# A change to a kernel

A Trainium2 kernel in raw Bass. Each change is traced through the code before it is run; then its result is given, and at the end why.

## The inputs

From the reference program:

~~~python
kernel_name = 'mk_early_fusion_d1_tok_img1024_r4_fbb018'
~~~

The reference program's inputs, by name, type and shape:

~~~text
x: float32 [4, 512, 256, 4]
txt: float32 [4, 512, 256]
L0_tok_weight: float32 [256, 4]
L0_tok_weighted_sum: float32 [256, 256]
L0_attn_w_qkv: float32 [384, 256]
L0_attn_w_proj: float32 [256, 256]
L0_attn_q_gain: float32 [16]
L0_ffn_Wfc_s: float32 [256, 1024]
L0_ffn_bfc_s: float32 [1024]
L0_ffn_Wproj_s: float32 [1024, 256]
L0_ffn_bproj_s: float32 [256]
L0_ffn_Wr: float32 [256, 8]
L0_ffn_Wfc: float32 [8, 256, 1024]
L0_ffn_bfc: float32 [8, 1024]
L0_ffn_Wproj: float32 [8, 1024, 256]
L0_ffn_bproj: float32 [8, 256]
~~~

## The kernel

This version passes the check below. Parts that the changes do not touch are left out, as marked.

~~~python
from contextlib import ExitStack
import numpy as np
import concourse.bass as bass
from concourse import mybir
F32, F16, BF16 = mybir.dt.float32, mybir.dt.float16, mybir.dt.bfloat16
I32, U32 = mybir.dt.int32, mybir.dt.uint32
ALU = mybir.AluOpType
ACT = mybir.ActivationFunctionType
AX = mybir.AxisListType
P = 128
BATCH, SX, ST, D, DP = 4, 512, 512, 256, 4
S = SX + ST
NT = S // P
NTX = SX // P
N = BATCH * S
TT = N // P
NH, NKV, HD = 16, 4, 16
NQK = NH + NKV
QKV = (NH + 2 * NKV) * HD
GRP = 64
NE, TOPK, HID = 8, 2, 1024
FJ = HID // P
KC = D // P
TS = 2 * P
RT = N * TOPK // TS + NE
# ... lines 26 to 28 left out
EARLY = 3
PART = 2048
# ... lines 31 to 34 left out
def attention_steps():
    return [(g, qc, j) for qc in range(2) for g in range(NKV) for j in range(4 * qc + 4)]
STEPS = attention_steps()
NS = len(STEPS)
NS0 = 4 * NKV
# ... lines 40 to 69 stand in the diff
    def begin(self, b):
        for r in self.n:
            start, per = (sum(bank_of(*s) == r for s in x) for x in (NO_BEFORE, WHOLE))
            self.n[r] = (b - 1) * per + start
    def add(self, name, t):
# ... lines 75 to 79 left out
def build(nc, x, txt, tok_w, tok_ws, w_qkv, w_proj, q_gain, Wfc_s, bfc_s, Wproj_s, bproj_s, Wr,
          Wfc, bfc, Wproj, bproj, c_ident, c_rope, c_mask, c_tri, c_tok, c_start, c_iota, c_base, out):
    ctx = ExitStack()
    def sb(name, shape, dt):
        return ctx.enter_context(nc.sbuf_tensor(name, shape, dt))
    def sem(name):
        return ctx.enter_context(nc.semaphore(name))
    fs_d = nc.dram_tensor("fs_d", (N, 2 * D), F16).ap()
    h2_d = nc.dram_tensor("h2_d", (N, D), F32).ap()
    slot_d = nc.dram_tensor("slot_d", (NE * N, 1), I32).ap()
# ... lines 90 to 93 left out
    def carve(nbytes):
        a = carved[0]
        carved[0] += nbytes // 2
        assert carved[0] <= (NE + 1) * EW
        return wts[:, a:a + nbytes // 2]
# ... lines 99 to 110 left out
    ro = carve(HT * NQK * HD * 4).bitcast(F32).rearrange("p (t h d) -> p t h d", t=HT, h=NQK)
    rtmp = hl_a.rearrange("p t d -> p (t d)")[:, 0:HT * NQK * HD].bitcast(F32).rearrange("p (t h d) -> p t h d", t=HT, h=NQK)
    qkv = carve(HT * QKV * 4).bitcast(F32).rearrange("p (t c) -> p t c", t=HT)
    assert carved[0] <= (NE + 1) * EW - 3 * 1024
# ... lines 115 to 120 stand in the diff
    x_sb = work[:, 4096:6144].rearrange("p (u c) -> p u c", u=2)
    xT = work[:, 6144:8192].rearrange("p (u k s) -> p u k s", u=2, k=8)
    a32 = work[:, 8192:9216].rearrange("p (t d) -> p t d", t=HT)
    w2 = work[:, 9216:11264].rearrange("p (k o) -> p k o", k=8)
# ... lines 125 to 131 left out
    stage = sb("stage", [P, 2, 1024], F32)
    yo = stage[:, 0].rearrange("p (u h d) -> p u h d", u=2, h=2)
    hb = stage[:, 1].rearrange("p (u h d) -> p u h d", u=2, h=2)
# ... lines 135 to 179 stand in the diff
        return ps[:, k, :].bitcast(F16)
    def tmp(off, n, dt):
        size = 4 if dt == F32 else 2
        a = wts[:, EARLY * EW + 16384 + off // 2:EARLY * EW + 16384 + off // 2 + n * size // 2]
        return a.bitcast(dt) if dt != F16 else a
    NW = 5
# ... lines 186 to 192 left out
    wtern = tmp(25600, NW * D, BF16)
    ws_in = tmp(28160, 2 * D, F32).rearrange("p (r c) -> p r c", r=2)
    w_bc = tmp(30208, D * DP, F32).rearrange("p (o d) -> p o d", d=DP)
    bfc_in = tmp(34304, P, F32)
    wr_in = tmp(34816, KC * NE, F32).rearrange("p (c e) -> p c e", c=KC)
# ... lines 198 to 203 stand in the diff
    gnthr = tmp(35968, 20, F32)
    wsT = tmp(36096, 2 * D, F32).rearrange("p (c o) -> p c o", c=2)
    consts = sem("consts_landed")
    zeroed = sem("presets_done")
    prep = sem("dve_setup_step")
    prep_ps = sem("setup_transposes")
    x_in = [sem("x_landed0"), sem("x_landed1")]
    txt_in = sem("txt_landed")
    filled = {r: sem(f"bank{r}_filled") for r in (6, 7)}
    taken = {r: sem(f"bank{r}_taken") for r in (6, 7)}
    a_norm, c_rms, c_norm = sem("a_norm_step"), sem("c_rms_step"), sem("c_norm_step")
    a_std, c_rms_std, c_std = sem("a_norm_std"), sem("c_rms_std"), sem("c_norm_std")
# ... lines 216 to 229 stand in the diff
    X_in = [sem("routed_x_landed0"), sem("routed_x_landed1")]
    Xs_in = [sem("shared_x_landed0"), sem("shared_x_landed1")]
    fT_ps, fT_sb, f_h, f_g, f_hi, f_lo, f_y, f_yo = (
        sem("ffn_x_transposed"), sem("ffn_xT_copied"), sem("hidden_ps"), sem("gelu_done"),
        sem("gelu_hi"), sem("gelu_lo"), sem("ffn_y_ps"), sem("ffn_y_ready"))
    comb = sem("combine_step")
    passed = sem("wait_passed")
    yo_out = [sem("y_stored0"), sem("y_stored1")]
    yg_in = [sem("routed_rows_landed0"), sem("routed_rows_landed1")]
    hb_in = [sem("h2_landed0"), sem("h2_landed1")]
# ... lines 240 to 243 left out
    def split_dst(e, q, part):
        a = e * EW + (0 if q < 2 else 2 * PART) + part * PART + (q % 2) * 1024
        return wts[:, a:a + 1024]
# ... lines 247 to 273 stand in the diff
        return copy(kT[64:128, 1, 2 * n:2 * n + 2, cols], src[64:128])
    def ends_group(m):
        return STEPS[m][2] == 4 * STEPS[m][1] + 3
# ... lines 277 to 279 left out
    const_loads = [
# ... lines 281 to 292 left out
    def _(sp):
        for dst, src in const_loads:
            sp.dma_start(dst, src).then_inc(consts, 16)
# ... lines 296 to 298 left out
        def load_txt(bt):
            sp.dma_start(h_sb[:, NTX:, :], txt[bass.ds(bt, 1)].rearrange("a (t p) d -> p (a t) d", p=P)
                         ).then_inc(txt_in, 16)
        fills = Fills()
# ... lines 303 to 309 stand in the diff
                    sp.wait_ge(taken[6], fills.n[6] + 1)
                    load_txt(b)
                if name == "c_norm_apply":
                    rows = bass.ds(bs * S + half * HT * P, HT * P)
                    sp.wait_ge(c_norm, L_STEPS * hh + L_STEPS)
                    sp.dma_start(fs_d[rows, :].rearrange("(t p) c -> p t c", p=P), hl_c).then_inc(stored, 16)
                    sp.dma_start(h2_d[rows, :].rearrange("(t p) c -> p t c", p=P),
                                 y_sb[:, HT * half:HT * half + HT, :]).then_inc(stored, 16)
                fills.add(name, t)
        def batch(b, before=True, after=True):
            if before:
                fills.begin(b)
            if after:
                if before:
# ... lines 324 to 335 stand in the diff
            batch(b)
        batch(BATCH - 1, after=False)
        def load_late(e):
            for q in range(4):
                dst = wts[:].rearrange("p (n s c) -> p n s c", s=2, c=PART)[:, 2 * e + q // 2, :,
                                                                           (q % 2) * 1024:(q % 2 + 1) * 1024]
                sp.dma_start(dst, wl_d[e - EARLY, q]).then_inc(late_in, 16)
        sp.wait_ge(w_out, 32 * 4 * (NE + 1 - EARLY))
# ... lines 344 to 346 left out
        beside(0, BATCH, LAST_HALF, more=False)
# ... lines 348 to 354 left out
        sp.wait_ge(texp_rdy, 2)
        sp.wait_ge(scat, 16 * 2 * TT)
        def load_tokens(t, which):
# ... lines 358 to 367 stand in the diff
            sp.dma_start(ys_d[bass.ds(t * TS, TS), :].rearrange("(p h) d -> p h d", h=2), yo[:, s]
                         ).then_inc(yo_out[s], 16)
        with sp.Fori(0, RT // 2 - 1) as i:
            for s in range(2):
                store_routed(i, s)
        def load_x(i, s):
            t = 2 * i + s
            sp.wait_ge(fT_ps, t - 1)
# ... lines 376 to 398 left out
        for s in range(2):
            sp.wait_ge(yo_out[s], 16 * (RT + FT) // 2)
    @block.gpsimd
    def _(pool):
        pool.memset(kT, 0.0).then_inc(zeroed, 1)
# ... lines 404 to 416 stand in the diff
            dst = stage[:, n % 2, :]
            if q >= 2:
                dst = dst.rearrange("p (j d) -> p j d", j=4)
            pool.dma_start(dst, chunk_src(e, q)).then_inc(w_in[n % 2], 16)
# ... lines 421 to 423 left out
        for n, (e, q) in enumerate(chunks):
# ... lines 425 to 430 left out
            if late:
                pool.wait_ge(w_out, 32 * late)
# ... lines 433 to 436 left out
            if e >= EARLY:
                for part in range(2):
                    pool.dma_start(wl_d[e - EARLY, q, :, part, :], split[:, part, :]).then_inc(w_out, 16)
# ... lines 440 to 446 stand in the diff
            pool.tensor_copy(scat_idx[:], posi[:, bass.ds(HT * hh, HT), :].rearrange("p t k -> p (t k)")).then_inc(scat_cp, 1)
            pool.tensor_copy(scat_tok[:], tok_id[:, bass.ds(HT * hh, HT)]).then_inc(scat_cp, 1)
            pool.wait_ge(scat_cp, 2 * hh + 2)
            pool.sem_inc(passed, 1)
# ... lines 451 to 455 left out
            pool.wait_ge(scat, 16 * 2 * HT * (hh + 1))
            pool.sem_inc(passed, 1)
        def gather(i, s):
# ... lines 459 to 466 stand in the diff
            for h in range(2):
# ... lines 468 to 482 stand in the diff
        def gather_pair(i, s):
            t = 2 * i + s
            if not (isinstance(t, int) and t < RT + 2):
# ... lines 486 to 489 left out
            pool.sem_inc(passed, 1)
# ... lines 491 to 498 left out
        with pool.Fori(RT // 2 + 1, (RT + FT) // 2) as i:
            gather_pair(i, 0)
            gather_pair(i, 1)
# ... lines 502 to 507 stand in the diff
                bs, half, hh = half_of(part, b, name)
                r = bank_of(name, t)
# ... lines 510 to 520 stand in the diff
                elif name == "a_turn":
                    act.copy(nT_a.rearrange("p u c s -> p u (c s)"), parts_of(r)).then_inc(taken[r], 1)
                elif name == "a_qkv":
                    if t == 0 and not (isinstance(hh, int) and hh == 0):
                        act.wait_ge(v_done, hh)
                    act.copy(qkv[:, t, :], ps[:, r, 0:QKV]).then_inc(taken[r], 1)
                elif name == "a_squares":
                    act.wait_ge(qk_step, QK_STEPS * hh + 2)
                    act.activation(qstd, ss, ACT.Sqrt, bias=eps[:, 1:2], scale=1.0 / HD).then_inc(qk_std, 1)
                elif name == "a_q" and own:
                    act.copy(qT[:, 2 * t:2 * t + 2, half * 512:half * 512 + 512], parts_of(r)).then_inc(taken[r], 1)
                elif name == "a_k" and own:
                    copy_keys(act.copy, t, half, parts_of(r)).then_inc(taken[r], 1)
                elif name == "c_rms":
                    act.wait_ge(c_rms, R_STEPS * hh + 2 * HT + 2)
                    act.activation(std_c[:], mv_c[:, :, 1], ACT.Sqrt, bias=eps[:, 1:2]).then_inc(c_rms_std, 1)
                elif name == "c_norm":
                    act.wait_ge(c_norm, L_STEPS * hh + 2 * HT)
                    act.activation(std_c[:], mv_c[:, :, 1], ACT.Sqrt, bias=eps[:, 0:1]).then_inc(c_std, 1)
                elif name in ("c_turn", "c_turn2"):
                    act.copy(nT_c.rearrange("p u c s -> p u (c s)"), parts_of(r)).then_inc(taken[r], 1)
                elif name == "c_logits":
                    act.mul(lg[:, 2 * t:2 * t + 2, :].rearrange("p t e -> p (t e)"),
                            ps[:, r, 0:4 * NE], 1.0 / WS).then_inc(taken[r], 1)
                fills.add(name, t)
        def batch(b, before=True, after=True):
            if before:
                fills.begin(b)
            for m, (g, qc, j) in enumerate(STEPS):
                w = min(512, 512 * (qc + 1) - P * j)
                for u in (2 * m, 2 * m + 1):
                    act.wait_ge(s_ps, NU * b + u + 1)
                    if m >= 2:
# ... lines 554 to 563 stand in the diff
        batch(BATCH - 1, after=False)
        beside(0, BATCH, LAST_HALF)
        act.wait_ge(top, SLOT_STEPS * 2 * BATCH)
        act.activation(small[:, 1, :], top_diff[:], ACT.Exp).then_inc(rt_act, 1)
        act.wait_ge(texp_rdy, 2)
        def gelu(i, s, shared):
# ... lines 570 to 574 left out
            for v in range(UJ):
# ... lines 576 to 578 left out
                for a in range(2):
                    j = 2 * v + a
                    ins = act.activation(G32[:, j, :], ps[:, v, a * TS:(a + 1) * TS], ACT.Gelu_apprx_tanh,
# ... lines 582 to 592 left out
    def _(dve):
        done = [0]
        def step(ins):
            done[0] += 1
# ... lines 597 to 605 stand in the diff
        step(dve.scalar_tensor_tensor(wabs, wbf, -1.0, wbf, ALU.mult, ALU.max))
        grouped = lambda a: a.rearrange("p (g c) -> p g c", c=GRP)
        spread = lambda a: a.rearrange("p (g c) -> p g c", c=1).broadcast_to([P, 20, GRP])
# ... lines 609 to 617 left out
        step(dve.tensor_tensor(wqq, wpos, wbf, ALU.subtract))
        step(dve.tensor_tensor(wtern, wbf, wqq, ALU.add))
        step(dve.tensor_scalar(wr_s, wr_in, WS, None, ALU.mult))
# ... lines 621 to 635 stand in the diff
                dve.bn_stats(st[:, t, :], src[:, t, :]).then_inc(done, 1)
            dve.wait_ge(done, base + HT)
            dve.sem_inc(passed, 1)
            for t in range(HT):
                dve.bn_aggr(mv[:, t, :], st[:, t, :]).then_inc(done, 1)
            if mean_square:
                dve.wait_ge(done, base + 2 * HT)
                dve.tensor_tensor(m2[:], mv[:, :, 0], mv[:, :, 0], ALU.mult).then_inc(done, 1)
                dve.wait_ge(done, base + 2 * HT + 1)
                dve.tensor_tensor(mv[:, :, 1], mv[:, :, 1], m2[:], ALU.add).then_inc(done, 1)
        def apply_norm(n, done, src, mv, std, rstd, hl, centre=True):
            dve.reciprocal(rstd[:], std[:]).then_inc(done, 1)
            dve.wait_ge(done, n + 1)
            for t in range(HT):
                if centre:
                    ins = dve.tensor_scalar(a32[:, t, :], src[:, t, :], mv[:, t, 0:1], rstd[:, t:t + 1],
                                            ALU.subtract, ALU.mult)
                else:
                    ins = dve.tensor_scalar(a32[:, t, :], src[:, t, :], rstd[:, t:t + 1], None, ALU.mult)
# ... lines 655 to 663 left out
        def beside(part, b, todo):
            for name, t in todo:
                bs, half, hh = half_of(part, b, name)
# ... lines 667 to 669 left out
                def qk(ins):
                    count[0] += 1
                    ins.then_inc(qk_step, 1)
# ... lines 673 to 684 stand in the diff
                elif name == "a_norm_apply":
                    dve.wait_ge(a_std, hh + 1)
                    apply_norm(A_STEPS * hh + 2 * HT, a_norm, h_sb[:, tiles, :], mv_a, std_a, rstd_a, hl_a)
                elif name == "a_squares":
                    count[0] = 0
                    dve.wait_ge(taken[7], fills.n[7])
# ... lines 691 to 742 left out
                elif name == "c_project":
                    two = slice(HT * half + 2 * t, HT * half + 2 * t + 2)
                    dve.tensor_tensor(y_sb[:, two, :], h_sb[:, two, :], ps[:, r, :].rearrange("p (t d) -> p t d", t=2),
                                      ALU.add).then_inc(taken[r], 1)
                elif name == "c_norm":
                    dve.wait_ge(taken[6], fills.n[6])
                    statistics(L_STEPS * hh, c_norm, y_sb[:, tiles, :], st_c, mv_c)
                elif name == "c_norm_apply":
                    dve.wait_ge(c_std, hh + 1)
                    apply_norm(L_STEPS * hh + 2 * HT, c_norm, y_sb[:, tiles, :], mv_c, std_c, rstd_c, hl_c)
# ... lines 753 to 759 stand in the diff
                        dve.max(tops[:, u, :], lsum[:, u, :]).then_inc(top, 1)
                    dve.wait_ge(top, now + 5)
                    dve.sem_inc(passed, 1)
                    for u in range(HT):
                        dve.max_index(topi[:, u, :], tops[:, u, :], lsum[:, u, :]).then_inc(top, 1)
# ... lines 765 to 793 stand in the diff
        def batch(b, before=True, after=True):
            if before:
                fills.begin(b)
            def take_sums(m, gi):
# ... lines 798 to 800 left out
                dve.tensor_copy(oT[:, gi % 2, :], ps[:, 4 + gi % 2, :]).then_inc(o_sb, 1)
            def divide(gi):
                qc, g = gi // NKV, gi % NKV
# ... lines 804 to 809 left out
                dve.tensor_tensor(
                    y_sb[:, 4 * qc:4 * qc + 4, 64 * g:64 * g + 64].rearrange("p t (h d) -> p t h d", h=4),
                    o[:, :, :, 0:HD], rec[:].rearrange("p t (h a) -> p t h a", a=1).broadcast_to([P, 4, 4, HD]),
                    ALU.mult).then_inc(y_done, 1)
            for m in range(NS + 2):
                if m >= 2 and ends_group(m - 2):
                    divide(group_of(m - 2))
                if 1 <= m <= NS and ends_group(m - 1):
# ... lines 818 to 833 stand in the diff
            k[0] += 1
            ins.then_inc(rt, 1)
# ... lines 836 to 841 left out
        route(dve.tensor_tensor_scan(small[:, 7, 0:NE], small[:, 6, 0:NE], small[:, 6, 0:NE], 0.0,
                                     ALU.add, ALU.bypass))
        route(dve.tensor_tensor(tge, starts[:].rearrange("p (t a) -> p t a", a=1).broadcast_to([P, RT, NE]),
# ... lines 845 to 857 stand in the diff
                                ALU.is_ge))
        route(dve.tensor_tensor(row_ge, row_ge, small[:, 8, 0:NE - 1].rearrange("p (a e) -> p a e", a=1)
# ... lines 860 to 866 stand in the diff
        route(dve.tensor_tensor(gate[:, 1, :], gate[:, 0, :], small[:, 1, :], ALU.mult))
        dve.wait_ge(texp_rdy, 2)
# ... lines 869 to 929 left out
        ffn_step(END - 1, 0, shared=True, last=1)
        ffn_step(END - 1, 1, shared=True, last=1)
# ... lines 932 to 951 stand in the diff
                bs, half, hh = half_of(part, b, name)
                r = bank_of(name, t)
# ... lines 954 to 968 stand in the diff
                elif name in ("a_turn", "c_turn", "c_turn2"):
                    src = hl_a if name == "a_turn" else hl_c
                    if t == 0:
                        if name == "a_turn":
                            pe.wait_ge(a_norm, A_STEPS * hh + A_STEPS)
                        elif name == "c_turn":
                            pe.wait_ge(c_rms, R_STEPS * hh + R_STEPS)
                        else:
                            pe.wait_ge(c_norm, L_STEPS * hh + L_STEPS)
                    for u in range(2):
                        for q in range(4):
                            ins = pe.transpose(parts_of(r)[:, u, q * P:(q + 1) * P],
                                               src[:, 2 * t + u, q * P:(q + 1) * P], identh[:])
                elif name == "a_qkv":
                    for q in range(4):
                        ins = pe.matmul(ps[:, r, 0:QKV], nT_a[:, t % 2, q, :], wq_t[:, q % 2, :], start=q == 0, stop=q == 3)
                elif name in ("c_project", "c_logits"):
                    width, weights = (D, wp_t) if name == "c_project" else (2 * NE, wr16)
                    for u in range(2):
                        for q in range(4):
                            ins = pe.matmul(ps[:, r, u * width:(u + 1) * width], nT_c[:, u, q, :], weights[:, q % 2, :],
                                            start=q == 0, stop=q == 3)
                elif name == "c_slots":
                    pe.wait_ge(top, SLOT_STEPS * hh + TOP_STEPS)
# ... lines 993 to 999 stand in the diff
                        pe.wait_ge(qk_step, QK_STEPS * hh + QK_STEPS)
                    for u in range(2):
                        for tile in range(HT):
                            h0 = 2 * (2 * t + u)
                            ins = pe.transpose(parts_of(r)[:, u, tile * P:(tile + 1) * P],
                                               qp[:, tile, h0:h0 + 2, :].rearrange("p h c -> p (h c)"), identh[:])
                elif name == "a_k":
                    for u in range(2):
                        for tile in range(HT):
                            ins = pe.transpose(parts_of(r)[:, u, tile * P:(tile + 1) * P], kp[:, tile, 2 * t + u, :],
# ... lines 1010 to 1013 left out
        def batch(b, before=True, after=True):
# ... lines 1015 to 1023 left out
            def scores(m):
                g, qc, j = STEPS[m]
# ... lines 1026 to 1037 left out
            def values(m):
                g, qc, j = STEPS[m]
# ... lines 1040 to 1044 left out
                for h in range(4):
                    ins = pe.matmul(ps[32 * h:32 * h + 32, 4 + gi % 2, off:off + w], vx[:, j, g, :],
# ... lines 1047 to 1049 left out
            def turn_sums(gi):
                pe.wait_ge(o_sb, NG * b + gi + 1)
                for t in range(4):
                    ins = pe.transpose(ps[:, 4 + gi % 2, t * P:(t + 1) * P], oT[:, gi % 2, t * P:(t + 1) * P], ident[:])
                ins.then_inc(oT_ps, 1)
            half_ready(0)
            for m in range(NS + 2):
# ... lines 1057 to 1060 left out
                if m >= 2 and ends_group(m - 2):
                    turn_sums(group_of(m - 2))
                if 1 <= m <= NS:
# ... lines 1064 to 1072 stand in the diff
            batch(b)
        batch(BATCH - 1, after=False)
        beside(0, BATCH, LAST_HALF)
        pe.wait_ge(texp_rdy, 2)
        pe.wait_ge(w_step, 3 * 4 * EARLY)
        pe.wait_ge(late_in, 16 * 4 * (NE + 1 - EARLY))
        HALF, END = RT // 2, (RT + FT) // 2
        def turn(i, s, shared=False):
# ... lines 1081 to 1087 left out
            for h in range(2):
                for q in range(4):
                    ins = pe.transpose(bank16(6 + s)[:, q * TS + h * P:q * TS + (h + 1) * P],
# ... lines 1091 to 1179 left out
~~~

## The check

Each version is built for the chip and then run in the instruction-level simulator with its race detector on. The run must end, and the outputs must be finite and agree with the reference within bounds. A version can fail by a data race, a semaphore race, a deadlock, NaN or inf, wrong values, a read of memory that it has not written, or a refusal by the build. The simulator fills memory that was never written with NaN and refuses most reads of bytes that still belong to an earlier tile.

## Change 1, to the kernel above

~~~diff
--- before.py
+++ after.py
@@ -40,30 +40,35 @@
 NU = 2 * NS
 NG = 2 * NKV
 HT = NT // 2
-FINISH = [[("c_rms", 0)], [("c_rms_apply", 0)], [("c_turn", 0)], [("c_project", 0)], [("c_turn", 1)],
-          [("c_project", 1)]]
-MIX = [s for t in range(HT) for s in ([("a_x_low", t), ("a_x_high", t)], [("a_mix", t)])]
-TAIL = [[("c_norm", 0), ("a_norm", 0)], [("c_norm_apply", 0), ("a_norm_apply", 0)],
-        [("c_turn2", 0), ("a_turn", 0)], [("c_logits", 0), ("a_qkv", 0)], [("c_turn2", 1), ("a_qkv", 1)],
-        [("c_logits", 1), ("a_turn", 1)], [("c_top2", 0), ("a_qkv", 2)], [("c_slots", 0), ("a_qkv", 3)],
-        [("a_squares", 0)], [("a_scale", 0)], [("a_rotary", 0)], [("a_pack_q", 0)], [("a_pack_k", 0)],
-        [("a_q", 0), ("a_q", 1)], [("a_q", 2), ("a_q", 3)]]
+FINISH = [[("c_turn", 0)], [("c_project", 0)], [("c_turn", 1)], [("c_project", 1)]]
+NORMS = [[("c_norm", 0), ("a_norm", 0)], [("c_norm_apply", 0), ("a_norm_apply", 0)]]
+PRODUCTS = [[("c_turn2", 0), ("a_turn", 0)], [("c_logits", 0), ("a_qkv", 0)], [("c_turn2", 1), ("a_qkv", 1)],
+            [("c_logits", 1), ("a_turn", 1)], [("c_top2", 0), ("a_qkv", 2)], [("c_slots", 0), ("a_qkv", 3)]]
+CHAIN = [[("a_squares", 0)], [("a_scale", 0)], [("a_rotary", 0)], [("a_pack_q", 0)], [("a_pack_k", 0)]]
+QUERIES = [[("a_q", 0), ("a_q", 1)], [("a_q", 2), ("a_q", 3)]]
 KEYS = [("a_k", 0), ("a_k", 1), ("a_v", 0)]
-SLOTS = [FINISH + TAIL + [KEYS], [[]] + FINISH + MIX + TAIL]
-SPARE = {"c_turn": 6, "c_project": 6, "c_turn2": 6, "c_logits": 6, "c_slots": 6, "a_x_high": 6,
-         "a_x_low": 7, "a_mix": 7, "a_turn": 7, "a_qkv": 7}
+def mixing(t):
+    return [[("m_x_low", t), ("m_x_high", t)], [("m_mix", t)]]
+SLOTS = [[[("c_rms", 0)], [("c_rms_apply", 0)] ] + mixing(0) + FINISH
+         + NORMS[:1] + mixing(1)[:1] + NORMS[1:] + mixing(1)[1:] + PRODUCTS
+         + CHAIN[:1] + mixing(2)[:1] + CHAIN[1:3] + mixing(2)[1:] + CHAIN[3:] + QUERIES + [KEYS],
+         [[], [("c_rms", 0)], [("c_rms_apply", 0)]] + mixing(3) + FINISH + NORMS + PRODUCTS + CHAIN + QUERIES]
+SPARE = {"c_turn": 6, "c_project": 6, "c_turn2": 6, "c_logits": 6, "c_slots": 6, "m_x_high": 6,
+         "m_x_low": 7, "m_mix": 7, "a_turn": 7, "a_qkv": 7}
 def bank_of(name, t):
     return 6 + t % 2 if name in ("a_q", "a_k") else SPARE.get(name)
 def stages(part, m, before=True, after=True):
     slots, steps = SLOTS[part], (NS0, NS - NS0)[part]
     chosen = [s for slot in slots[m * len(slots) // steps:(m + 1) * len(slots) // steps] for s in slot]
-    return [s for s in chosen if (before or s[0][0] != "c") and (after or s[0][0] != "a")]
+    absent = ("" if before or part == 1 else "c") + ("" if after else "m" if part == 0 else "am")
+    return [s for s in chosen if s[0][0] not in absent]
 def all_stages(part, before=True, after=True):
     return [s for m in range((NS0, NS - NS0)[part]) for s in stages(part, m, before, after)]
-FIRST_HALF = [s for slot in MIX + TAIL for s in slot if s[0][0] == "a"] + KEYS
-LAST_HALF = [s for slot in FINISH + TAIL for s in slot if s[0][0] == "c"]
+FIRST_MIX = [s for t in range(HT) for slot in mixing(t) for s in slot]
+FIRST_HALF = [s for slot in NORMS + PRODUCTS + CHAIN + QUERIES for s in slot if s[0][0] == "a"] + KEYS
+LAST_HALF = [s for slot in SLOTS[0] for s in slot if s[0][0] == "c"]
 WHOLE = all_stages(0) + all_stages(1) + KEYS
-NO_BEFORE = FIRST_HALF + all_stages(0, before=False) + all_stages(1) + KEYS
+NO_BEFORE = FIRST_MIX + FIRST_HALF + all_stages(0, before=False) + all_stages(1) + KEYS
 class Fills:
     def __init__(self):
         self.n = {6: 0, 7: 0}
@@ -115,6 +120,13 @@
     carved[0] = max(carved[0], NE * EW)
     nT_c = carve(2 * 512 * 2).rearrange("p (u c s) -> p u c s", u=2, c=4)
     hl_c = carve(HT * 2 * D * 2).rearrange("p (t d) -> p t d", t=HT)
+    lg = carve(HT * 2 * NE * 4).bitcast(F32).rearrange("p (t e) -> p t e", t=HT)
+    lsum, tops, pos = (carve(HT * NE * 4).bitcast(F32).rearrange("p (t e) -> p t e", t=HT) for _ in range(3))
+    topi = carve(HT * NE * 4).bitcast(U32).rearrange("p (t e) -> p t e", t=HT)
+    tri, ones_h = carve(P * 2), carve(P * 2)
+    member = carve(HT * NE * 2).rearrange("p (t e) -> p t e", t=HT)
+    topf, posf = (carve(2 * HT * 4).bitcast(F32).rearrange("p (k t) -> p k t", k=2) for _ in range(2))
+    chosen, pos_of = (carve(2 * HT * NE * 4).bitcast(F32).rearrange("p (k t e) -> p k t e", k=2, t=HT) for _ in range(2))
     work = sb("work", [P, 11264], F32)
     h_sb = work[:, 0:2048].rearrange("p (t d) -> p t d", t=NT)
     y_sb = work[:, 2048:4096].rearrange("p (t d) -> p t d", t=NT)
@@ -135,45 +147,35 @@
     split = sb("split", [P, 2, 1024], F16)
     ident = sb("ident", [P, P], F32)
     identh = sb("identh", [P, P], F16)
-    identb = sb("identb", [P, P], BF16)
     mask = sb("mask", [P, P], F16)
     wp_t = sb("wp_t", [P, KC, D], BF16)
     gain = sb("gain", [P, NH], F32)
     wr16 = sb("wr16", [P, KC, 2 * NE], F16)
     bfc_t = sb("bfc_t", [P, (NE + 1) * FJ], F32)
-    lg = sb("lg", [P, HT, 2 * NE], F32)
-    lsum, tops = (sb(n, [P, HT, NE], F32) for n in ("lsum", "tops"))
-    topi = sb("topi", [P, HT, NE], U32)
-    topf = sb("topf", [P, 2, HT], F32)
-    chosen = sb("chosen", [P, 2, HT, NE], F32)
-    member = sb("member", [P, HT, NE], F16)
-    pos = sb("pos", [P, HT, NE], F32)
-    pos_of = sb("pos_of", [P, 2, HT, NE], F32)
-    posf = sb("posf", [P, 2, HT], F32)
     next_slot = sb("next_slot", [P, NE], F32)
     base_slot = sb("base_slot", [P, NE], F32)
     top_diff = sb("top_diff", [P, TT], F32)
-    zeros = sb("zeros", [P, P], I32)
     scat_idx = sb("scat_idx", [P, 2 * HT], I32)
     scat_tok = sb("scat_tok", [P, HT], I32)
     eps = sb("eps", [P, 2], F32)
+    mixed = sb("mixed", [P, NTX, D], F32)
     st_a, st_c = (sb(n, [P, HT, 6], F32) for n in ("st_a", "st_c"))
     mv_a, mv_c = (sb(n, [P, HT, 2], F32) for n in ("mv_a", "mv_c"))
     std_a, std_c = (sb(n, [P, HT], F32) for n in ("std_a", "std_c"))
     rstd_a, rstd_c = (sb(n, [P, HT], F32) for n in ("rstd_a", "rstd_c"))
     m2 = sb("m2", [P, HT], F32)
     rec = sb("rec", [P, 4, 4], F32)
-    tri = sb("tri", [P, P], F16)
-    ones_h = sb("ones_h", [P, P], F16)
     tok_id = sb("tok_id", [P, TT], I32)
     starts = sb("starts", [P, RT], F32)
     iota8 = sb("iota8", [P, NE], F32)
-    gate = sb("gate", [P, 2, TT], F32)
+    late_small = work[:, 8192 + (NE + 1) * D:]
+    gate = late_small[:, 0:2 * TT].rearrange("p (k t) -> p k t", k=2)
+    late_int = late_small[:, 2 * TT:].bitcast(I32)
+    row = late_int[:, 0:2 * TT].rearrange("p (t k) -> p t k", k=2)
+    texp = late_int[:, 64:64 + RT]
+    tstart = late_int[:, 128:128 + RT]
+    slot = late_int[:, 192:192 + 2 * RT]
     posi = sb("posi", [P, TT, 2], I32)
-    row = sb("row", [P, TT, 2], I32)
-    texp = sb("texp", [P, RT], I32)
-    tstart = sb("tstart", [P, RT], I32)
-    slot = sb("slot", [P, 2 * RT], I32)
     idxc = sb("idxc", [P, 2, 4], I32)
     ps = ctx.enter_context(nc.psum_tensor("ps", [P, 8, 512], F32))
     def bank16(k):
@@ -198,6 +200,7 @@
     wr_s = tmp(34944, KC * NE, F32).rearrange("p (c e) -> p c e", c=KC)
     tri_in = tmp(35072, P, F32)
     mask_in = tmp(38144, P, F32)
+    identb = tmp(38656, P, BF16)
     gsum = tmp(35584, 20, F32)
     gscale = tmp(35712, 20, BF16)
     gthr = tmp(35840, 20, F32)
@@ -216,14 +219,14 @@
     qk_step, qk_std, v_done = sem("qk_step"), sem("qk_std"), sem("values_placed")
     s_ps, e_done, pv = sem("scores_ps"), sem("exp_done"), sem("pv_done")
     o_sb, oT_ps, rec_d, y_done = sem("o_copied"), sem("o_transposed"), sem("den_recip"), sem("y_done")
-    stored = sem("tokens_stored")
+    stored, h_mixed = sem("tokens_stored"), sem("mixed_x_in_h")
     w_in = [sem("stage_landed0"), sem("stage_landed1")]
     w_step, w_out, w_early = sem("weight_step"), sem("late_split_stored"), sem("early_weights_ready")
     late_in = sem("late_weights_landed")
     bp_in, slot0 = sem("bproj_landed"), sem("slot_table_cleared")
     rt, rt_act = sem("route_step"), sem("route_exp")
     scat, slots_known, scat_cp = sem("slots_scattered"), sem("slots_known"), sem("scatter_operands")
-    slot_in = [sem("first_tokens_landed"), sem("tokens_landed")]
+    slot_in = [sem("tokens_landed0"), sem("tokens_landed1"), sem("tokens_landed2")]
     texp_rdy = sem("tile_table_ready")
     top = sem("top2_step")
     ic = sem("index_column")
@@ -247,27 +250,29 @@
     def tiles_of(i, s, d):
         n = s + d
         return i + n // 2, n % 2
-    small = work[:, 2048:2560].rearrange("p (n c) -> p n c", n=16)
-    smalli = work[:, 2560:2624].bitcast(I32)
+    small = work[:, 4096:4608].rearrange("p (n c) -> p n c", n=16)
+    smalli = work[:, 4608:4672].bitcast(I32)
     row_s = split[:].rearrange("p a b -> p (a b)").bitcast(F32)
     row_ge = row_s[:, 0:2 * TT * (NE - 1)].rearrange("p (t e) -> p t e", e=NE - 1)
     row_f, row_skip = row_s[:, 512:512 + 2 * TT], row_s[:, 640:640 + 2 * TT]
-    tcount = work[:, 2624:2624 + RT]
-    tskip = work[:, 2688:2688 + RT]
-    tge = work[:, 2752:2752 + RT * NE].rearrange("p (t e) -> p t e", e=NE)
-    tgs = work[:, 3072:3072 + RT * NE].rearrange("p (t e) -> p t e", e=NE)
-    FIRST = 4
-    PREP_TERN, PREP_ALL = 20, 20 + 4 + 8
+    tcount = work[:, 4672:4672 + RT]
+    tskip = work[:, 4736:4736 + RT]
+    tge = work[:, 4800:4800 + RT * NE].rearrange("p (t e) -> p t e", e=NE)
+    tgs = work[:, 5120:5120 + RT * NE].rearrange("p (t e) -> p t e", e=NE)
+    LOADS = [0, 2, 8, RT]
+    PREP_MIX, PREP_TERN, PREP_ALL = 9, 30, 32
     def parts_of(r):
         return bank16(r).rearrange("p (u c) -> p u c", u=2)
     def half_of(part, b, name):
+        if name[0] == "m":
+            return b + 1, 0, 2 * b + 2
         if name[0] == "c":
             return (b - 1, 1, 2 * b - 1) if part == 0 else (b, 0, 2 * b)
         return (b, 1, 2 * b + 1) if part == 0 else (b + 1, 0, 2 * b + 2)
     def act_takes(name, t):
         if name in ("a_q", "a_k"):
             return t % 2 == 1
-        return name in ("a_x_low", "a_mix", "a_turn", "a_qkv", "c_turn", "c_turn2", "c_logits")
+        return name in ("m_x_low", "m_x_high", "m_mix", "a_turn", "a_qkv", "c_turn", "c_turn2", "c_logits")
     def copy_keys(copy, n, half, src):
         cols = slice(half * 512, half * 512 + 512)
         copy(kT[0:64, 0, 2 * n:2 * n + 2, cols], src[0:64])
@@ -303,7 +308,7 @@
         def beside(part, b, todo, more=True):
             for name, t in todo:
                 bs, half, hh = half_of(part, b, name)
-                if name == "a_x_high" and t < 2:
+                if name == "m_x_high" and t < 2:
                     sp.wait_ge(filled[6], fills.n[6] + 1)
                     load_x_tile(bs, t + 2)
                 if name == "c_project" and t == 1 and half == 1 and more:
@@ -324,12 +329,12 @@
                     sp.wait_ge(filled[6], fills.n[6])
                 load_x_tile(b + 1, 0)
                 load_x_tile(b + 1, 1)
-            beside(0, b, all_stages(0, before=before))
-            beside(1, b, all_stages(1, after=after))
+            beside(0, b, all_stages(0, before, after))
+            beside(1, b, all_stages(1, before, after))
         load_x_tile(0, 0)
         load_x_tile(0, 1)
         load_txt(0)
-        beside(1, -1, FIRST_HALF)
+        beside(1, -1, FIRST_MIX + FIRST_HALF)
         sp.wait_ge(filled[6], fills.n[6])
         batch(0, before=False)
         with sp.Fori(1, BATCH - 1) as b:
@@ -358,10 +363,9 @@
             first_slot = sp.value_load(tstart[0:1, bass.ds(t, 1)], min_val=0, max_val=NE * N - TS)
             sp.dma_start(slot[:, bass.ds(2 * t, 2)], slot_d[bass.ds(first_slot, TS), :]
                          .rearrange("(p h) a -> p (h a)", h=2)).then_inc(slot_in[which], 16)
-        with sp.Fori(0, FIRST) as t:
-            load_tokens(t, 0)
-        with sp.Fori(FIRST, RT) as t:
-            load_tokens(t, 1)
+        for run in range(3):
+            with sp.Fori(LOADS[run], LOADS[run + 1]) as t:
+                load_tokens(t, run)
         def store_routed(i, s):
             t = 2 * i + s
             sp.wait_ge(f_yo, t + 1)
@@ -404,13 +408,13 @@
         pool.memset(vx, 0.0).then_inc(zeroed, 1)
         pool.memset(eps[:, 0:1], EPS_LN).then_inc(zeroed, 1)
         pool.memset(eps[:, 1:2], EPS_RMS).then_inc(zeroed, 1)
-        pool.memset(ones_h[:], 1.0).then_inc(zeroed, 1)
-        pool.memset(zeros[:], 0).then_inc(zeroed, 1)
+        pool.memset(ones_h, 1.0).then_inc(zeroed, 1)
+        zeros = mixed[:, 0, :].bitcast(I32)
+        pool.memset(zeros, 0).then_inc(zeroed, 1)
         pool.wait_ge(zeroed, 6)
         pool.memset(vx[:, :, :, HD:HD + 1], 1.0).then_inc(zeroed, 1)
-        for r in range(NE * N // (P * P)):
-            pool.dma_start(slot_d[r * P * P:(r + 1) * P * P, :].rearrange("(p t) a -> p (t a)", p=P), zeros[:]
-                           ).then_inc(slot0, 16)
+        assert NE * N == P * D
+        pool.dma_start(slot_d.rearrange("(p t) a -> p (t a)", p=P), zeros).then_inc(slot0, 16)
         chunks = [(e, q) for e in range(NE + 1) for q in range(4)]
         def load(n):
             e, q = chunks[n]
@@ -440,7 +444,7 @@
                 late += 1
             if n + 2 < len(chunks):
                 load(n + 2)
-        pool.wait_ge(slot0, 16 * (NE * N // (P * P)))
+        pool.wait_ge(slot0, 16)
         with pool.Fori(0, 2 * BATCH) as hh:
             pool.wait_ge(slots_known, hh + 1)
             pool.sem_inc(passed, 1)
@@ -459,8 +463,6 @@
             t = 2 * i + s
             if not (isinstance(t, int) and t < 2):
                 pool.wait_ge(fT_ps, t - 1)
-            if isinstance(t, int) and t < 2:
-                pool.wait_ge(slot_in[0], 16 * FIRST)
             pool.tensor_copy(idxc[:, s, 0:2], slot[:, bass.ds(2 * t, 2)]).then_inc(ic, 1)
             pool.wait_ge(ic, t + 1)
             pool.sem_inc(passed, 1)
@@ -468,15 +470,15 @@
                 pool.indirect_dma_start(
                     out=X[:, s, h, :], out_offset=None, in_=fs_d,
                     in_offset=bass.IndirectOffsetOnAxis(ap=idxc[:, s, h:h + 1], axis=0)).then_inc(X_in[s], 16)
-        gather(0, 0)
-        gather(0, 1)
-        with pool.Fori(1, FIRST // 2) as i:
-            gather(i, 0)
-            gather(i, 1)
-        pool.wait_ge(slot_in[1], 16 * (RT - FIRST))
-        with pool.Fori(FIRST // 2, RT // 2) as i:
-            gather(i, 0)
-            gather(i, 1)
+        for run in range(3):
+            pool.wait_ge(slot_in[run], 16 * (LOADS[run + 1] - LOADS[run]))
+            if run == 0:
+                gather(0, 0)
+                gather(0, 1)
+            else:
+                with pool.Fori(LOADS[run] // 2, LOADS[run + 1] // 2) as i:
+                    gather(i, 0)
+                    gather(i, 1)
         for s in range(2):
             pool.wait_ge(yo_out[s], 16 * (RT // 2))
         pool.wait_ge(texp_rdy, 3)
@@ -502,6 +504,7 @@
     @block.scalar
     def _(act):
         act.wait_ge(zeroed, 7)
+        act.wait_ge(slot0, 16)
         fills = Fills()
         def beside(part, b, todo):
             for name, t in todo:
@@ -510,11 +513,12 @@
                 own = act_takes(name, t)
                 if own:
                     act.wait_ge(filled[r], fills.n[r] + 1)
-                if name == "a_x_low":
-                    act.copy(xT[:, t % 2, 0:4, :], ps[:, r, :].rearrange("p (k s) -> p k s", k=4)
+                if name in ("m_x_low", "m_x_high"):
+                    k0 = 0 if name == "m_x_low" else 4
+                    act.copy(xT[:, t % 2, k0:k0 + 4, :], ps[:, r, :].rearrange("p (k s) -> p k s", k=4)
                              ).then_inc(taken[r], 1)
-                elif name == "a_mix":
-                    act.copy(h_sb[:, t, :], ps[:, r, 0:D]).then_inc(taken[r], 1)
+                elif name == "m_mix":
+                    act.copy(mixed[:, t, :], ps[:, r, 0:D]).then_inc(taken[r], 1)
                 elif name == "a_norm":
                     act.wait_ge(a_norm, A_STEPS * hh + 2 * HT)
                     act.activation(std_a[:], mv_a[:, :, 1], ACT.Sqrt, bias=eps[:, 0:1]).then_inc(a_std, 1)
@@ -554,10 +558,10 @@
                         act.wait_ge(pv, NS * b + m - 1)
                     act.activation(pbuf[:, u % 4, :, 0:w], ps[:, 2 * (u % 2):2 * (u % 2) + 2, 0:w], ACT.Exp,
                                    scale=HD ** -0.5).then_inc(e_done, 1)
-                beside(qc, b, stages(qc, m - NS0 * qc, before or qc == 1, after or qc == 0))
+                beside(qc, b, stages(qc, m - NS0 * qc, before, after))
             if after:
                 beside(1, b, KEYS)
-        beside(1, -1, FIRST_HALF)
+        beside(1, -1, FIRST_MIX + FIRST_HALF)
         batch(0, before=False)
         with act.Fori(1, BATCH - 1) as b:
             batch(b)
@@ -597,9 +601,16 @@
             ins.then_inc(prep, 1)
             dve.wait_ge(prep, done[0])
         dve.wait_ge(consts, 16 * len(const_loads))
+        dve.wait_ge(prep_ps, 1)
+        step(dve.tensor_copy(wsT, ps[:, 2, :].rearrange("p (c o) -> p c o", c=2)))
+        for d in range(DP):
+            for c in range(KC):
+                step(dve.tensor_tensor(w2[:, 2 * d + c, :], wsT[:, c, :], w_bc[:, :, d], ALU.mult))
+        assert done[0] == PREP_MIX
+        step(dve.tensor_copy(bfc_t[:], ps[:, 3, 0:(NE + 1) * FJ]))
         step(dve.tensor_copy(identh[:], ident[:]))
-        step(dve.tensor_copy(identb[:], ident[:]))
-        step(dve.tensor_copy(tri[:], tri_in))
+        step(dve.tensor_copy(identb, ident[:]))
+        step(dve.tensor_copy(tri, tri_in))
         step(dve.tensor_copy(mask[:], mask_in))
         w5f = w5.rearrange("p r c -> p (r c)")
         step(dve.tensor_copy(wbf, w5f))
@@ -621,15 +632,10 @@
         step(dve.tensor_copy(wr16[:, :, 0:NE], wr_s))
         step(dve.tensor_tensor(wr16[:, :, NE:], wr_s, wr16[:, :, 0:NE], ALU.subtract))
         assert done[0] == PREP_TERN
-        dve.wait_ge(prep_ps, 1)
-        step(dve.tensor_copy(wsT, ps[:, 2, :].rearrange("p (c o) -> p c o", c=2)))
-        step(dve.tensor_copy(bfc_t[:], ps[:, 3, 0:(NE + 1) * FJ]))
+        dve.wait_ge(prep_ps, 2)
         t16 = ps[:, 0, :].bitcast(BF16).rearrange("p (c o) -> p c o", c=2)
         step(dve.tensor_copy(wq_t, t16[:, :, 0:QKV]))
         step(dve.tensor_copy(wp_t[:], ps[:, 1, :].bitcast(BF16).rearrange("p (c o) -> p c o", c=2)[:, :, 0:D]))
-        for d in range(DP):
-            for c in range(KC):
-                step(dve.tensor_tensor(w2[:, 2 * d + c, :], wsT[:, c, :], w_bc[:, :, d], ALU.mult))
         assert done[0] == PREP_ALL
         def statistics(base, done, src, st, mv, mean_square=False):
             for t in range(HT):
@@ -673,12 +679,12 @@
                     dve.wait_ge(qk_step, QK_STEPS * hh + count[0])
                 if own:
                     dve.wait_ge(filled[r], fills.n[r] + 1)
-                if name == "a_x_high":
-                    dve.tensor_copy(xT[:, t % 2, 4:8, :], ps[:, r, :].rearrange("p (k s) -> p k s", k=4)
-                                    ).then_inc(taken[r], 1)
-                elif name == "a_norm":
+                if name == "a_norm":
                     if half == 0:
                         dve.wait_ge(taken[7], fills.n[7])
+                        dve.tensor_copy(h_sb[:, 0:NTX, :], mixed[:]).then_inc(h_mixed, 1)
+                        dve.wait_ge(h_mixed, bs + 1)
+                        dve.sem_inc(passed, 1)
                     else:
                         dve.wait_ge(txt_in, 16 * bs + 16)
                     statistics(A_STEPS * hh, a_norm, h_sb[:, tiles, :], st_a, mv_a)
@@ -753,7 +759,7 @@
                 elif name == "c_top2":
                     now = SLOT_STEPS * hh
                     dve.wait_ge(taken[6], fills.n[6])
-                    dve.tensor_tensor(lsum[:], lg[:, :, 0:NE], lg[:, :, NE:], ALU.add).then_inc(top, 1)
+                    dve.tensor_tensor(lsum, lg[:, :, 0:NE], lg[:, :, NE:], ALU.add).then_inc(top, 1)
                     dve.wait_ge(top, now + 1)
                     dve.sem_inc(passed, 1)
                     for u in range(HT):
@@ -765,29 +771,29 @@
                     dve.tensor_tensor(top_diff[:, bass.ds(HT * hh, HT)], tops[:, :, 1], tops[:, :, 0], ALU.subtract
                                       ).then_inc(top, 1)
                     dve.wait_ge(top, now + 10)
-                    dve.tensor_copy(topf[:].rearrange("p k t -> p t k"), topi[:, :, 0:2]).then_inc(top, 1)
+                    dve.tensor_copy(topf.rearrange("p k t -> p t k"), topi[:, :, 0:2]).then_inc(top, 1)
                     dve.wait_ge(top, now + 11)
-                    dve.tensor_tensor(chosen[:].rearrange("p k t e -> p (k t) e"),
-                                      topf[:].rearrange("p k (t a) -> p (k t) a", a=1).broadcast_to([P, 2 * HT, NE]),
+                    dve.tensor_tensor(chosen.rearrange("p k t e -> p (k t) e"),
+                                      topf.rearrange("p k (t a) -> p (k t) a", a=1).broadcast_to([P, 2 * HT, NE]),
                                       iota8[:].rearrange("p (a e) -> p a e", a=1).broadcast_to([P, 2 * HT, NE]),
                                       ALU.is_equal).then_inc(top, 1)
                     dve.wait_ge(top, now + 12)
-                    dve.tensor_tensor(member[:], chosen[:, 0], chosen[:, 1], ALU.add).then_inc(top, 1)
+                    dve.tensor_tensor(member, chosen[:, 0], chosen[:, 1], ALU.add).then_inc(top, 1)
                 elif name == "c_slots":
                     now = SLOT_STEPS * hh
                     each_tile = lambda a: a.rearrange("p (a e) -> p a e", a=1).broadcast_to([P, HT, NE])
-                    dve.tensor_tensor(pos[:], ps[:, r, 0:HT * NE].rearrange("p (t e) -> p t e", e=NE),
+                    dve.tensor_tensor(pos, ps[:, r, 0:HT * NE].rearrange("p (t e) -> p t e", e=NE),
                                       each_tile(next_slot[:]), ALU.add).then_inc(top, 1)
                     dve.wait_ge(top, now + 14)
                     dve.tensor_tensor(next_slot[:], next_slot[:], ps[:, r, HT * NE:HT * NE + NE], ALU.add
                                       ).then_inc(taken[r], 1)
-                    dve.tensor_tensor(pos_of[:], chosen[:], pos[:].rearrange("p (a t) e -> p a t e", a=1)
+                    dve.tensor_tensor(pos_of, chosen, pos.rearrange("p (a t) e -> p a t e", a=1)
                                       .broadcast_to([P, 2, HT, NE]), ALU.mult).then_inc(top, 1)
                     dve.wait_ge(top, now + 15)
-                    dve.tensor_reduce(posf[:].rearrange("p k t -> p (k t)"), pos_of[:].rearrange("p k t e -> p (k t) e"),
+                    dve.tensor_reduce(posf.rearrange("p k t -> p (k t)"), pos_of.rearrange("p k t e -> p (k t) e"),
                                       AX.X, ALU.add).then_inc(top, 1)
                     dve.wait_ge(top, now + 16)
-                    dve.tensor_copy(posi[:, bass.ds(HT * hh, HT), :], posf[:].rearrange("p k t -> p t k")).then_inc(top, 1)
+                    dve.tensor_copy(posi[:, bass.ds(HT * hh, HT), :], posf.rearrange("p k t -> p t k")).then_inc(top, 1)
                     dve.wait_ge(top, now + 17)
                     dve.sem_inc(slots_known, 1)
                 fills.add(name, t)
@@ -818,16 +824,15 @@
                     take_sums(m - 1, group_of(m - 1))
                 if m < NS:
                     qc = STEPS[m][1]
-                    beside(qc, b, stages(qc, m - NS0 * qc, before or qc == 1, after or qc == 0))
+                    beside(qc, b, stages(qc, m - NS0 * qc, before, after))
             if after:
                 beside(1, b, KEYS)
-        beside(1, -1, FIRST_HALF)
+        beside(1, -1, FIRST_MIX + FIRST_HALF)
         batch(0, before=False)
         with dve.Fori(1, BATCH - 1) as b:
             batch(b)
         batch(BATCH - 1, after=False)
         beside(0, BATCH, LAST_HALF)
-        dve.wait_ge(stored, 32 * 2 * BATCH)
         dve.wait_ge(taken[6], fills.n[6])
         k = [0]
         def route(ins):
@@ -845,13 +850,13 @@
                                 small[:, 7, 0:NE].rearrange("p (a e) -> p a e", a=1).broadcast_to([P, RT, NE]),
                                 ALU.is_ge))
         route(dve.tensor_reduce(tcount, tge[:, :, 0:NE - 1], AX.X, ALU.add))
-        dve.tensor_copy(texp[:], tcount).then_inc(texp_rdy, 1)
+        dve.tensor_copy(texp, tcount).then_inc(texp_rdy, 1)
         route(dve.tensor_scalar(small[:, 8, 0:NE], small[:, 6, 0:NE], -1.0, float(N), ALU.mult, ALU.add))
         route(dve.tensor_tensor(tgs, tge, small[:, 8, 0:NE].rearrange("p (a e) -> p a e", a=1)
                                 .broadcast_to([P, RT, NE]), ALU.mult))
         route(dve.tensor_reduce(tskip, tgs[:, :, 0:NE - 1], AX.X, ALU.add))
         route(dve.tensor_tensor(tskip, tskip, starts[:], ALU.add))
-        dve.tensor_scalar(tstart[:], tskip, float(NE * N - TS), None, ALU.min).then_inc(texp_rdy, 1)
+        dve.tensor_scalar(tstart, tskip, float(NE * N - TS), None, ALU.min).then_inc(texp_rdy, 1)
         route(dve.tensor_copy(row_f, posi[:].rearrange("p t k -> p (t k)")))
         route(dve.tensor_tensor(row_ge, row_f.rearrange("p (t a) -> p t a", a=1).broadcast_to([P, 2 * TT, NE - 1]),
                                 base_slot[:, 1:NE].rearrange("p (a e) -> p a e", a=1).broadcast_to([P, 2 * TT, NE - 1]),
@@ -860,7 +865,7 @@
                                 .broadcast_to([P, 2 * TT, NE - 1]), ALU.mult))
         route(dve.tensor_reduce(row_skip, row_ge, AX.X, ALU.add))
         route(dve.tensor_tensor(row_f, row_f, row_skip, ALU.subtract))
-        dve.tensor_copy(row[:].rearrange("p t k -> p (t k)"), row_f).then_inc(texp_rdy, 1)
+        dve.tensor_copy(row.rearrange("p t k -> p (t k)"), row_f).then_inc(texp_rdy, 1)
         dve.wait_ge(rt_act, 1)
         route(dve.tensor_scalar(small[:, 4, :], small[:, 1, :], 1.0, None, ALU.add))
         route(dve.reciprocal(gate[:, 0, :], small[:, 4, :]))
@@ -932,20 +937,24 @@
         finish(END - 1, 1, True)
     @block.tensor
     def _(pe):
-        pe.wait_ge(prep, PREP_TERN)
-        wt = wtern.rearrange("p (r c) -> p r c", r=NW)
-        for r in range(NW):
-            for c in range(KC):
-                dst = ps[:, 0 if r < 3 else 1, :].bitcast(BF16)
-                o = c * 512 + (r if r < 3 else r - 3) * P
-                pe.transpose(dst[:, o:o + P], wt[:, r, c * P:(c + 1) * P], identb[:])
+        pe.wait_ge(consts, 16 * len(const_loads))
         for r in range(2):
             for c in range(KC):
                 pe.transpose(ps[:, 2, c * D + r * P:c * D + r * P + P], ws_in[:, r, c * P:(c + 1) * P], ident[:])
         nb = (NE + 1) * FJ
         pe.transpose(ps[:, 3, 0:nb], bfc_in[0:nb, :], ident[0:nb, 0:nb]).then_inc(prep_ps, 1)
-        pe.wait_ge(prep, PREP_ALL)
-        pe.wait_ge(zeroed, 7)
+        pe.wait_ge(prep, PREP_MIX)
+        def turn_ternary():
+            pe.wait_ge(prep, PREP_TERN)
+            wt = wtern.rearrange("p (r c) -> p r c", r=NW)
+            for r in range(NW):
+                for c in range(KC):
+                    dst = ps[:, 0 if r < 3 else 1, :].bitcast(BF16)
+                    o = c * 512 + (r if r < 3 else r - 3) * P
+                    ins = pe.transpose(dst[:, o:o + P], wt[:, r, c * P:(c + 1) * P], identb)
+            ins.then_inc(prep_ps, 1)
+            pe.wait_ge(prep, PREP_ALL)
+            pe.wait_ge(zeroed, 7)
         fills = Fills()
         def beside(part, b, todo):
             for name, t in todo:
@@ -954,15 +963,15 @@
                 if r and not (isinstance(fills.n[r], int) and fills.n[r] == 0):
                     pe.wait_ge(taken[r], fills.n[r])
                 ins = None
-                if name in ("a_x_low", "a_x_high"):
-                    if name == "a_x_low":
+                if name in ("m_x_low", "m_x_high"):
+                    if name == "m_x_low":
                         pe.wait_ge(x_in[t % 2], 32 * bs + 16 * (t // 2) + 16)
                     xv = x_sb[:, t % 2, :].rearrange("p (i d) -> p d i", d=DP)
                     for k in range(4):
-                        kk = k + (4 if name == "a_x_high" else 0)
+                        kk = k + (4 if name == "m_x_high" else 0)
                         d, c = kk // 2, kk % 2
                         ins = pe.transpose(ps[:, r, k * P:(k + 1) * P], xv[:, d, c * P:(c + 1) * P], ident[:])
-                elif name == "a_mix":
+                elif name == "m_mix":
                     pe.wait_ge(taken[6], fills.n[6])
                     for k in range(8):
                         ins = pe.matmul(ps[:, r, 0:D], xT[:, t % 2, k, :], w2[:, k, :], start=k == 0, stop=k == 7)
@@ -993,7 +1002,7 @@
                     for u in range(HT + 1):
                         dst = ps[:, r, u * NE:(u + 1) * NE]
                         for v in range(min(u + 1, HT)):
-                            ins = pe.matmul(dst, tri[:] if v == u else ones_h[:], member[:, v, :],
+                            ins = pe.matmul(dst, tri if v == u else ones_h, member[:, v, :],
                                             start=v == 0, stop=v == min(u, HT - 1))
                 elif name == "a_q":
                     if t == 0:
@@ -1064,9 +1073,11 @@
                     values(m - 1)
                 if m < NS:
                     qc = STEPS[m][1]
-                    beside(qc, b, stages(qc, m - NS0 * qc, before or qc == 1, after or qc == 0))
+                    beside(qc, b, stages(qc, m - NS0 * qc, before, after))
             if after:
                 beside(1, b, KEYS)
+        beside(1, -1, FIRST_MIX)
+        turn_ternary()
         beside(1, -1, FIRST_HALF)
         batch(0, before=False)
         with pe.Fori(1, BATCH - 1) as b:
~~~

### Trace

1. Hunks in order.
 - Schedule: the `a_x_*`/`a_mix` stages become `m_*`, moved between stages of `SLOTS`; `absent` filters; `NO_BEFORE` gains `FIRST_MIX`.
 - Carving: `lg`, `lsum`, `tops`, `pos`, `topi`, `tri`, `ones_h`, `member`, `topf`, `posf`, `chosen`, `pos_of` move into `wts` behind `hl_c`.
 - SBUF: `mixed` is added; `gate`, `row`, `texp`, `tstart`, `slot` move to the tail of `work`; `identb` becomes a `tmp`; `zeros` becomes part of `mixed`.
 - Semaphores: `h_mixed` is new, `slot_in` has three entries.
 - `small`, `tge` and relatives move from columns 2048.. to 4096..; `LOADS` and the `PREP_*` constants change.
 - SP: token loads in three runs. Pool: one slot-table DMA and three gather runs.
 - ACT takes `m_x_high` and writes `mixed`, after a `slot0` wait.
 - DVE: setup is reordered, `mixed` is copied into `h_sb`, and `dve.wait_ge(stored, ...)` goes.
 - PE: `ws_in` and `bfc_in` first, then `FIRST_MIX`, then `turn_ternary`.

2. Stage lists. `NS` is 48, `NS0` 16. `SLOTS[0]` has 28 slots over 16 steps: step 0 takes slot 0, step 15 takes slots 26 and 27. `SLOTS[1]` has 24 over 32; step 2 takes slot 1, `c_rms`. That is attention step 18, and `divide` for step 15 is issued at 17. Does the filter drop the right stages? For b=0, part 0 drops "c". For the last batch, part 0 drops "m" and part 1 drops "am". SP, ACT, DVE and PE all call `stages`/`all_stages` with the same flags, and `NO_BEFORE` is the sum of what precedes batch 1, so the fill counts agree.

3. Setup counts. DVE does 1 `wsT` copy and 8 `w2` products, 9 = `PREP_MIX`. The former 20 steps plus the `bfc_t` copy give 30 = `PREP_TERN`; `wq_t` and `wp_t` give 32. PE raises `prep_ps` to 1 after banks 2 and 3, and to 2 after banks 0 and 1. Could bank 3 be rewritten while DVE still reads it? After `PREP_MIX` PE writes only banks 6 and 7, then 0 and 1 after step 30, so no bank collision of the kind the Trainium skill's PSUM page describes. Before it raises `prep_ps` to 2, PE waits for steps that DVE reaches on `prep_ps` 1 alone, and it waits for step 32 only after that, so there is no cycle.

4. `identb` occupies `tmp` bytes 38656 to 38911, directly after `mask_in` (38144 + 512). DVE writes it before step 30 and PE reads it after. DVE's carved writes for `hl_a` come after its wait on `prep_ps` 2. The carve lines that would show what else lies there are left out.

5. `zeros`. Pool memsets `mixed[:, 0, :]`, waits `zeroed` 6, and the DMA moves 128 x 256 = 32768 = `NE * N` words. Can ACT's first `m_mix` overwrite it too soon? `act.wait_ge(slot0, 16)` stands first; the full 16 is the completion the Trainium skill's DMA page demands.

6. `m_*` stages. For t=0, PE fills bank 7 (`m_x_low`) and bank 6; ACT copies both into `xT[:, 0]`. `m_mix` waits `taken[6]` explicitly and `taken[7]` through the general wait, so both halves are present. At t=2 ACT rewrites `xT[:, 0]`; it had waited for `filled[7]` of `m_mix` 0, so that read is finished. SP reloads `x_sb` slot 0 for tile 2 only after `filled[6]` of `m_x_high` 0. `x_in[0]` for bs=1 is awaited at 48 and then 64: two loads each batch, consistent.

7. `mixed` to `h_sb`. DVE waits `taken[7]` at the full count, so all four ACT copies are done, then copies and waits `h_mixed` at `bs + 1` (1, 2, 3, 4). Is `h_sb[:, 0:4]` still needed by `c_project`? `c_norm` in the same slot precedes it and waits `taken[6]`, which `c_project` raises. Can ACT write the next batch's `mixed[:, 0]` before this copy? ACT's `a_norm` waits on statistics issued after the copy had completed, and that wait precedes the next `m_mix`.

8. Setup-to-loop waits. PE now reaches `zeroed` inside `turn_ternary`; `FIRST_MIX` reads none of those presets. ACT needs only pool's progress. In part 0 `a_squares` on DVE waits for bank 7 to be taken; ACT takes `m_mix` 1 before its own `a_squares`, so no cycle arises.

9. Tail buffers. `late_small` starts at 10496 with 768 columns; `gate` takes 64, and the integers end at 64 + 272 = 336. They overlie `w2`, last read by `m_mix` for batch 3, whose results DVE had waited for through `taken[7]`. `small` and its relatives end at 5440 in `x_sb`, whose last PE reads are ordered the same way. Whether `X` or `G32` also lies there is in left-out lines.

10. Token runs: 2, 6 and 32 loads, with thresholds 32, 96 and 512. Gather trips are i=0, then 1 to 3, then 4 to 19. Every index is covered after its run has landed.

11. Removed `stored` wait. `small` leaves `y_sb`, so its own reason is gone. Does the gather from `fs_d` still follow the stores? `texp_rdy` formerly carried that order. SP still passes lines 348 to 354 before the token loads. `hl_c` lies in expert `NE`'s slot, so loading that expert needs the stores finished; the deciding wait is left out.

12. Space. The new carvings add 960 halves after 3072; against a base 4064 halves past `NE * EW` this ends at 8096 of the slot, within the assertion. Standalone tensors lose 3840 bytes and gain 4096.

13. New life in expert `NE`'s slot. `pos_of` and `posf` are used by DVE after it raises `taken[6]` for the last `c_slots`. Does the last expert's load wait long enough? A wait on `top`, `slots_known` or `scat` covers it; one on `filled[6]` or `taken[6]` would leave a race. That wait is in the left-out lines, so no fault is shown.

14. Every printed order closes. The riskiest new access is the routing scratch in the last expert's slot, whose closing line is not printed; the riskiest printed one is DVE's `mixed` copy, closed by ACT's `a_norm` wait. The forecast is a pass, with a data race at the late load as the main alternative.

Verdict before the run: it passes the check (chance of passing: 64 in 100).

### Result

The version failed with a data race.

~~~text
RaceCondition: Single-core race (core 0)
WRITE(split) without proper synchronization with prior op READ(split) that updates late_split_stored to 768, but this WRITE only waited on late_split_stored >= 0. The prior op is SDMA packets on SWDGE queue 0 (qPoolDynamic) engines 0,1,2,3,4,5,6,7,8,9,10,11,12,13,14,15 (#84 on engine 0).
Prior Instruction I-807 :  PL DMACopy out=[dt.float16@wl_d_set+6030336:[[2048, 128], [1, 1024]]] in=[dt.float16@split_set+1024:[[2048, 128], [1, 1024]]] queue=qPoolDynamic mode=Copy oob_is_err=True cce_op=AluOpType.bypass single_packet=False ant_dge_precooked=False  update:S[late_split_stored]+=16
Current Instruction I-4593 : DVE TensorCopy out=[dt.float32@split_set+512:[[1024, 128], [1, 64]]] in=[dt.int32@posi_set:[[64, 128], [1, 64]]]  update:S[route_step]++1
~~~

## Trying a fix

The current instruction, I-4593, is DVE's copy of `posi` into `row_f`, column 512 of the float32 view of `split`. Its wait on `late_split_stored` (`w_out`) is 0. The prior instruction, I-807, is Pool's store of `split[:, 1]` to `wl_d`, bringing `w_out` to 768: 6 late experts x 4 quarters x 2 parts x 16. Only SP waits for that 768, before issuing the last `c_norm_apply` stores. Those raise `stored` to 32 * 2 * BATCH = 256, for which DVE formerly waited before routing. Removing that line cut the chain. A repair must order DVE's `split` writes after `w_out` 768. Waiting for `w_out` directly would cover `row_f`, `row_ge` and `row_skip`; restoring `stored` also returns the order that `texp_rdy` carried to other engines.

~~~diff
--- before.py
+++ after.py
@@ -834,4 +834,5 @@
         batch(BATCH - 1, after=False)
         beside(0, BATCH, LAST_HALF)
+        dve.wait_ge(stored, 32 * 2 * BATCH)
         dve.wait_ge(taken[6], fills.n[6])
         k = [0]
~~~

SP passes `w_out` 768 before it issues the last stores, so `stored` 256 places every Pool read of `split` before the routing writes. SP issues those stores without needing any routing result, so no cycle arises, and no count or space total moves. What remains is a second fault: the scratch in the last expert's slot, or the new places in `work`, may meet a load whose wait is left out. A pass is likelier than that. Chance of passing: 77 in 100.

The patched version passed the check.

The run confirms that the restored wait removes the reported race and that no second fault shows in the check; the patched version was not run on a chip. The patch cures the fault with more order than `split` needs: all routing again waits for the last token stores, and the change's removal of that wait is given up. A wait for `w_out` at 768 just before `row_f` would be narrower. The word "must" in the try holds only while the routing scratch stays in `split`: giving `row_s` other free bytes would also remove this fault. That `texp_rdy` must carry this order is not shown.

## Why change 1 failed

The rule comes from the message and the Trainium skill's DMA page: of a DMA's counts only the full completion count shows that it is finished, so an engine that goes by that semaphore may rewrite its source only behind that count, waited for directly or through another semaphore. Before the change a chain through SP gave DVE this order without naming the buffer. On a chip a late store would read routing numbers as weights. Whether it would be late was not run, but no printed line prevents it.

The trace in hindsight. Step 11 went wrong. It says "`small` leaves `y_sb`, so its own reason is gone", and looked for what else the removed wait served only in `fs_d` and `hl_c`, never among the other DVE writes after it.

The printed code held the answer: `row_s = split[:].rearrange("p a b -> p (a b)").bitcast(F32)` stands unchanged beside the moved `small` lines. Listing each scratch buffer of the routing block would have met `split`, which no step visited.

Step 14's "Every printed order closes" is therefore false. Its alternative, a race at the late load, named the right kind of failure at another place. The patched version keeps the scratch in the last expert's slot that step 13 questioned, and passed. The recounted figures in steps 2 and 9 hold.

To carry over. When a change removes a wait, list every later read and write on that engine, and on the engines that it signals afterwards, and follow what the semaphore's producer had itself waited for; an unmoved alias, here `row_s` on `split`, may rely on that transitive order.
